# A change to a kernel

A Trainium2 kernel in raw Bass. Each change is traced through the code before it is run; then its result is given, and at the end why.

## The inputs

From the reference program:

~~~python
kernel_name = 'mk_adj_preln_d4_adj_r2_87f797'
~~~

The reference program's inputs, by name, type and shape:

~~~text
x: float32 [4096, 256]
adj: float32 [4096, 4096]
L0_gnn_weightr: float32 [256, 256]
L0_gnn_weightd: float32 [256, 256]
L0_gnn_bias: float32 [256]
L1_gnn_W1: float32 [512, 256]
L1_gnn_W2: float32 [512, 256]
L2_gnn_W: float32 [256, 256]
L2_gnn_b: float32 [256]
L3_gnn_W: float32 [256, 256]
L3_gnn_a: float32 [512, 1]
L3_gnn_wtrans: float32 [512, 256]
~~~

## The kernel

This version passes the check below. Parts that the changes do not touch are left out, as marked.

~~~python
import concourse.bass as bass
from concourse import mybir
from contextlib import ExitStack
P = 128
def gnn_stack(nc, x_in, adj_t, adj, w_gcn, b_gcn, w_conv1, w_conv2, w_gcn2, b_gcn2,
              w_att_t, a_att, w_trans, out):
    f32, f16, bf16, u8, i32 = (mybir.dt.float32, mybir.dt.float16, mybir.dt.bfloat16,
                               mybir.dt.uint8, mybir.dt.int32)
    ALU, ACT, AX = mybir.AluOpType, mybir.ActivationFunctionType, mybir.AxisListType
    N, F = x_in.shape
    NT = N // P
    CH = 512
    NC = N // CH
    TPC = CH // P
    FB = F // P
    PANELS = 2
    GROUPS = NT // PANELS
    STAGES = 4
    QW = 1024
    NQ = N // QW
    HALF = N // 2
    YW = F + 1
    RING = 8
    EPS = 1e-5
    SC = 2048.0
    BIG = 3e38
    EVACS = [2, 2, 2, 1]
    KB = [4, 4, 4, 2]
    WQ = 4
    xs = nc.dram_tensor("x_spill", (N, F), f32).ap()
    hs = nc.dram_tensor("h_spill", (N, F), f32).ap()
    def chunk_rows(t, c):
        return t.rearrange("(c t p) f -> c p t f", p=P, t=TPC)[c, :, :, :]
    ctx = ExitStack()
    with ctx:
        def sb(name, shape, dt):
            return ctx.enter_context(nc.sbuf_tensor(name, shape, dt))
        def sem(name):
            return ctx.enter_context(nc.semaphore(name))
        Y_WORDS = NT * 2 * YW
        big = sb("big", [P, Y_WORDS + NT * CH], f32)
        feat = sb("feat", [P, NT * F], f32)
        work = sb("work", [P, 10240], f32)
        def words(t, lo, n):
            return t[:, lo:lo + n]
        adj8 = words(big, 0, N * NT // 4).bitcast(u8).rearrange("p (j n) -> p j n", j=NT)
        feat32 = feat[:, :].rearrange("p (j f) -> p j f", j=NT)
        parts = feat[:, :].bitcast(f16).rearrange("p (j h f) -> p j h f", j=NT, h=2)
        T_sb = words(work, 0, 2048).rearrange("p (k n) -> p k n", k=4)
        stage = words(work, 2048, 2048).bitcast(bf16).rearrange("p (s j n) -> p s j n", s=STAGES, j=PANELS)
        h_ring = words(work, 4096, 2048).bitcast(f16).rearrange("p (s t h f) -> p s t h f", s=2, t=TPC, h=2)
        g_ring = words(work, 4096, 2048).rearrange("p (s t f) -> p s t f", s=2, t=TPC)
# ... lines 53 to 56 left out
        hs32 = words(work, 9216 + 2 * F, 2 * F).rearrange("p (s f) -> p s f", s=2)
        quarter = words(work, 0, NQ * QW).rearrange("p (q n) -> p q n", q=NQ)
        quarter16 = words(work, 8192, QW).bitcast(bf16).rearrange("p (s n) -> p s n", s=2)
        Yb = words(big, 0, Y_WORDS).rearrange("p (j s f) -> p j s f", j=NT, s=2)
        mask = words(big, Y_WORDS, NT * CH).rearrange("p (j n) -> p j n", j=NT)
        wt_sb = words(work, 8192, 1024).rearrange("p (k f) -> p k f", k=FB)
        t_row = words(work, 0, 4096)
        E = words(work, 4096, RING * CH).rearrange("p (s n) -> p s n", s=RING)
        R = words(work, 8192, 2 * TPC * F).rearrange("p (s t f) -> p s t f", s=2, t=TPC)
        rows = words(feat, 0, 2 * HALF).rearrange("p (s n) -> p s n", s=2)
        AB = words(feat, 4096, WQ * CH).rearrange("p (q n) -> p q n", q=WQ)
# ... lines 68 to 98 left out
        sc = sb("sc", [P, 16], f32)
        g_own, g_all, g_pow, g_scale, g_inv = (sc[:, k:k + 1] for k in range(5))
        v_hi, v_lo, v_rng, v_r, v_R, v_c1, v_c2, v_nR = (sc[:, k:k + 1] for k in range(5, 13))
        vext = sb("vext", [P, 2, NC], f32)
        hsum = sb("hsum", [P, FB, NC], f32)
        hsum1 = sb("hsum1", [P, FB], f32)
        ps = ctx.enter_context(nc.psum_tensor("ps", [P, 8, 512], f32))
        def out_slot(t):
            return ps[:, 6 + t // 2, (t % 2) * F:(t % 2 + 1) * F]
        quarter_in = [sem(f"quarter_in{q}") for q in range(NQ)]
        small_in, weights_in = sem("small_in"), sem("weights_in")
        x_in_s = [sem(f"x_in{s}") for s in range(2)]
        parts_in = [sem(f"parts_in{c}") for c in range(NC)]
        x_out = [sem(f"x_out{s}") for s in range(2)]
        h_out = [sem(f"h_out{s}") for s in range(2)]
        memset_done, consts_ready = sem("memset_done"), sem("consts_ready")
        cast8_done, cast16_done = sem("cast8_done"), sem("cast16_done")
        deg_used, deg_done = sem("deg_used"), sem("deg_done")
        lncol_ready, h0_done = sem("lncol_ready"), sem("h0_done")
# ... lines 118 to 120 left out
        scaled_ready, hi_split, split_done = sem("scaled_ready"), sem("hi_split"), sem("split_done")
        panel_ready, group_done = sem("panel_ready"), sem("group_done")
        ht1_ready, evac_done, out_ready = sem("ht1_ready"), sem("evac_done"), sem("out_ready")
        out_used = [sem(f"out_used{l}") for l in range(4)]
        hs_ready, hi_ready, post_done = sem("hs_ready"), sem("hi_ready"), sem("post_done")
        gown_ready, gall_ready = sem("gown_ready"), sem("gall_ready")
        ht_ready, ht_evac, ht_used, ht_summed = sem("ht_ready"), sem("ht_evac"), sem("ht_used"), sem("ht_summed")
        y_ps_ready, y_evac, uv_ready, cols_ready = sem("y_ps_ready"), sem("y_evac"), sem("uv_ready"), sem("cols_ready")
# ... lines 129 to 138 left out
        x3_in, fin_ready, fin_out = sem("x3_in"), sem("fin_ready"), sem("fin_out")
        def wait(eng, s, v):
            if not isinstance(v, int) or v > 0:
                eng.wait_ge(s, v)
        block = ctx.enter_context(nc.Block())
        LG = NC * GROUPS
        EVAC_BASE = [NC * sum(EVACS[:l]) for l in range(5)]
        X_USES = {0: 1, 2: 2, 3: 3}
        X_STORES = {0: 0, 2: 1, 3: 2}
        HI_BASE = {0: 0, 2: NT, 3: 2 * NT}
        W_NEEDED = [32, 48, 64, 96, 128]
        H = NC // 2
        @block.sync
        def _(sp):
            def load_quarter(j, q):
                sp.dma_start(quarter[:, q, :], adj_t.rearrange("(j p) (q n) -> j q p n", p=P, q=NQ)[j, q, :, :])\
                  .then_inc(quarter_in[q], 16)
            def load_x(src, c, s):
                sp.dma_start(x_ring[:, s, :, :], chunk_rows(src, c)).then_inc(x_in_s[s], 16)
            def load_weights(l):
                src = [w_gcn, w_conv1, w_conv2, w_gcn2][l]
                sp.dma_start(w_sb[:, 0:KB[l], :], src.rearrange("(k p) f -> p k f", p=P)).then_inc(weights_in, 16)
                if l in (0, 3):
                    sp.dma_start(bias_row, (b_gcn if l == 0 else b_gcn2).partition_broadcast(P)).then_inc(weights_in, 16)
            load_x(x_in, 0, 0)
            for q in range(NQ):
                load_quarter(0, q)
            load_x(x_in, 1, 1)
            sp.dma_start(w3t_sb[:, :, :], w_att_t.rearrange("(k p) f -> p k f", p=P)).then_inc(small_in, 16)
            sp.dma_start(a_sb[:, :, :], a_att.rearrange("(k p) f -> p k f", p=P)).then_inc(small_in, 16)
            def panels(c, s, last):
                for t in range(TPC):
                    if last and t == TPC - 1:
                        continue
                    for q in range(NQ):
                        sp.wait_ge(cast8_done, (c * TPC + t) * NQ + q + 1)
                        sp.wait_ge(cast16_done, (c * TPC + t) * NQ + q + 1)
                        load_quarter(c * TPC + t + 1, q)
            with sp.Fori(0, H - 1) as r:
                for s in range(2):
                    panels(2 * r + s, s, False)
                    sp.wait_ge(h0_done, (2 * r + s + 1) * TPC)
                    load_x(x_in, 2 * r + s + 2, s)
# ... lines 182 to 187 left out
            def reload(l, c):
                sp.wait_ge(group_done, l * LG + (NC - 1) * GROUPS + (c + 1) * TPC // PANELS)
                sp.wait_ge(h_out[c % 2], 16 * (l * H + c // 2 + 1))
                sp.dma_start(feat32[:, c * TPC:(c + 1) * TPC, :], chunk_rows(hs, c)).then_inc(parts_in[c], 16)
            for l in range(4):
                nxt = {0: None, 1: (2, xs), 2: (3, xs), 3: None}[l]
                def store(c, s):
                    sp.wait_ge(post_done, l * NC + c + 1)
                    if l != 1:
                        sp.dma_start(chunk_rows(xs, c), x_ring[:, s, :, :]).then_inc(x_out[s], 16)
                    sp.dma_start(chunk_rows(hs, c), g_ring[:, s, :, :]).then_inc(h_out[s], 16)
                def refill(c, s, cc):
                    sp.wait_ge(x_out[s], 16 * (X_STORES[l] * H + cc + 1))
                    load_x(x_in if l == 0 else xs, c + 2, s)
                with sp.Fori(0, H - 1) as r:
                    for s in range(2):
                        store(2 * r + s, s)
# ... lines 205 to 222 left out
            for s in range(2):
                sp.dma_start(wt_sb[:, :, s * F:(s + 1) * F],
                             w_trans[s * F:(s + 1) * F, :].rearrange("(k p) f -> p k f", p=P)).then_inc(weights_in, 16)
            def load_mask(c, g):
                src = adj_t.rearrange("(g t p) (c n) -> g c p t n", p=P, t=TPC, n=CH)
                sp.dma_start(mask[:, g * TPC:(g + 1) * TPC, :], src[g, c, :, :, :]).then_inc(mask_in[g], 16)
            def load_row(i, h):
                sp.dma_start(rows[:, h, :], adj.rearrange("(i p) (h n) -> i h p n", p=P, h=2)[i, h, :, :])\
                  .then_inc(row_in[h], 16)
            sp.wait_ge(panel_ready, 4 * LG)
            for g in range(NC):
                load_mask(0, g)
            sp.wait_ge(ht_ready, NC)
            for h in range(2):
                load_row(0, h)
            def chunk_rows_loads(i0):
                for t in range(1, TPC):
                    for h in range(2):
                        sp.wait_ge(row_used, (i0 + t - 1) * 4 + 2 * h + 2)
                        load_row(i0 + t, h)
            chunk_rows_loads(0)
            def att_loads(c):
                for h in range(2):
                    sp.wait_ge(row_used, (c + 1) * TPC * 4 - 4 + 2 * h + 2)
                    load_row((c + 1) * TPC, h)
                chunk_rows_loads((c + 1) * TPC)
                for g in range(NC):
                    sp.wait_ge(lin_ready, c * 2 * NT + (NT + (g + 1) * TPC))
                    load_mask(c + 1, g)
            with sp.Fori(0, NC - 1) as c:
                att_loads(c)
            for s in range(2):
                sp.wait_ge(x_out[s], 16 * 3 * H)
                sp.wait_ge(h_out[s], 16 * 4 * H)
        @block.gpsimd
        def _(pool):
            nc.gpsimd.memset(strip[:, :, :], 0.0).then_inc(memset_done, 1)
            nc.gpsimd.memset(ident32[:, :], 0.0).then_inc(memset_done, 1)
            nc.gpsimd.memset(ones16[:, :], 1.0).then_inc(consts_ready, 1)
            pool.wait_ge(memset_done, 2)
            eye = strip[:, 4:8, :]
            nc.gpsimd.affine_select(out=eye, in_=eye, compare_op=ALU.not_equal, fill=1.0, base=0,
                                    pattern=[[0, 4], [-1, P]], channel_multiplier=1).then_inc(consts_ready, 1)
            nc.gpsimd.affine_select(out=ident32[:, :], in_=ident32[:, :], compare_op=ALU.not_equal, fill=1.0,
                                    base=0, pattern=[[-1, P]], channel_multiplier=1).then_inc(consts_ready, 1)
            pool.wait_ge(cast8_done, NT * NQ)
            pool.wait_ge(cast16_done, NT * NQ)
            def stage_group(n, c, g):
                wait(pool, group_done, n - STAGES + 1)
                nc.gpsimd.tensor_copy(stage[:, g % STAGES, :, :],
                                      adj8[:, g * PANELS:(g + 1) * PANELS, bass.ts(c, CH)]).then_inc(panel_ready, 1)
            for l in range(4):
                for g in range(GROUPS):
                    if l == 2 and g == STAGES:
                        pool.wait_ge(gown_ready, 1)
                        nc.gpsimd.partition_all_reduce(g_all, g_own, P, bass.bass_isa.ReduceOp.max
                                                       ).then_inc(gall_ready, 1)
                    stage_group(l * LG + g, 0, g)
                with pool.Fori(1, NC) as c:
                    for g in range(GROUPS):
                        stage_group(c * GROUPS + (l * LG + g), c, g)
            pool.wait_ge(panel_ready, 4 * LG)
            nc.gpsimd.memset(Yb[:, :, :, F:YW], 1.0).then_inc(ones_set, 1)
            pool.wait_ge(my_ready, 1)
            K = 4
            with pool.Fori(0, NC) as c:
                k = [0]
                def link(ins):
                    k[0] += 1
                    ins.then_inc(pool_step, 1)
                    pool.wait_ge(pool_step, c * K + k[0])
                D, M = R[:, 0, :, :], R[:, 1, :, :]
                pool.wait_ge(att_evac, c * 2 * TPC + 2 * TPC)
                link(nc.gpsimd.tensor_tensor(D, D, M, ALU.add))
                link(nc.gpsimd.tensor_tensor(M, mean_y.rearrange("p (a f) -> p a f", a=1).to_broadcast([P, TPC, F]),
                                             lone[:, bass.ds(c * TPC, TPC)].rearrange("p (t a) -> p t a", a=1)
                                             .to_broadcast([P, TPC, F]), ALU.mult))
                nc.gpsimd.tensor_tensor(D, D, M, ALU.add).then_inc(elu_in, 1)
                pool.wait_ge(x3_in, c * 16 + 16)
                link(nc.gpsimd.tensor_tensor(x3, x3, ones16[:, 0:1].rearrange("p (t a) -> p t a", a=1)
                                             .to_broadcast([P, TPC, F]), ALU.subtract))
                pool.wait_ge(elu_out, c + 1)
                link(nc.gpsimd.tensor_tensor(D, D, x3, ALU.add))
                nc.gpsimd.tensor_tensor(D, D, M, ALU.add).then_inc(fin_ready, 1)
        @block.scalar
        def _(act):
            def copy(out_, in_, **kw):
                return nc.scalar.activation(out_, in_, ACT.Copy, **kw)
            def std_of(n, out_=std, in_=var_e):
                act.wait_ge(var_ready, n)
                nc.scalar.activation(out_, in_, ACT.Sqrt).then_inc(std_ready, 1)
            def load_chunk(c, s):
                for t in range(TPC):
                    for q in range(NQ):
                        act.wait_ge(quarter_in[q], (c * TPC + t) * 16 + 16)
                        wait(act, deg_used, (c * TPC + t) * NQ + (q - 1))
                        copy(quarter16[:, q % 2, :], quarter[:, q, :]).then_inc(cast16_done, 1)
                std_of(c + 1)
                act.wait_ge(lncol_ready, c + 1)
                for t in range(TPC):
                    nc.scalar.activation(feat32[:, bass.ds(c * TPC + t, 1), :], x_ring[:, s, t:t + 1, :], ACT.Relu,
                                         bias=shift_c[:, t:t + 1], scale=scale_c[:, t:t + 1]).then_inc(h0_done, 1)
            load_chunk(0, 0)
            load_chunk(1, 1)
            with act.Fori(1, H) as r:
                for s in range(2):
                    load_chunk(r * 2 + s, s)
            std_of(NC + 1, deg_std, deg1)
            act.wait_ge(wa_ps_ready, 1)
            copy(wa_sb[:, :, :], ps[:, 7, 0:2 * FB].rearrange("p (k s) -> p k s", s=2)).then_inc(wa_ready, 1)
            def split_his(base):
                with act.Fori(0, NT // 2) as r:
                    for t in range(2):
                        act.wait_ge(scaled_ready, r * 2 + (base + t + 1))
                        copy(parts[:, bass.ds(r * 2 + t, 1), 0, :], hs32[:, t:t + 1, :]).then_inc(hi_split, 1)
            for l in range(4):
                if l in (0, 2):
                    split_his(0 if l == 0 else NT)
                def evac(c, e, s):
                    if e == 0:
                        wait(act, out_ready, c * TPC + l * NT)
                    if l in (1, 2) and e == 0:
                        act.wait_ge(ht1_ready, c + (NC * (l - 1) + 1))
                        bank = 4
                    else:
                        half = GROUPS // 2 if (l == 0 and e == 0) else GROUPS
                        act.wait_ge(group_done, c * GROUPS + (l * LG + half))
                        bank = 2 * e if l == 0 else 2 * s
                    copy(T_sb[:, 2 * e:2 * e + 2, :], ps[:, bank:bank + 2, :]).then_inc(evac_done, 1)
                def post(c, s, cc):
                    wait(act, h_out[s], cc * 16 + 16 * H * l)
                    if l != 1:
                        std_of(c + (NC + 2 + NC * {0: 0, 2: 1, 3: 2}[l]))
                    for t in range(TPC):
                        if l == 1:
                            act.wait_ge(out_ready, c * TPC + (NT + (t | 1) + 1))
                            nc.scalar.activation(g_ring[:, s, t, :], out_slot(t), ACT.Relu, scale=1.0 / SC)\
                              .then_inc(out_used[1], 1)
                        else:
                            act.wait_ge(hs_ready, c * TPC + (HI_BASE[l] + t + 1))
                            nc.scalar.activation(h_ring[:, s, t, 0, :], hs32[:, t % 2, :], ACT.Relu)\
                              .then_inc(hi_ready, 1)
                def chunk(c, s, cc_prev):
                    evac(c, 0, s)
                    if cc_prev is not None:
                        post(c - 1, 1 - s, cc_prev)
                    if EVACS[l] == 2:
                        evac(c, 1, s)
                chunk(0, 0, None)
                chunk(1, 1, 0)
                chunk(2, 0, 0)
                with act.Fori(1, H - 1) as r:
                    chunk(r * 2 + 1, 1, r)
                    chunk(r * 2 + 2, 0, r)
                chunk(NC - 1, 1, H - 1)
                post(NC - 1, 1, H - 1)
            def ht_copy(c):
                act.wait_ge(ht_ready, c + 1)
                wait(act, ht_used, c - 1)
                wait(act, ht_summed, c - 1)
                k = 2 * (c % 2)
                copy(T_sb[:, k:k + 2, :], ps[:, k:k + 2, :]).then_inc(ht_evac, 1)
            act.wait_ge(panel_ready, 4 * LG)
            ht_copy(0)
            for c in range(NC):
                if c + 1 < NC:
                    ht_copy(c + 1)
                for t in range(TPC):
                    act.wait_ge(y_ps_ready, c * TPC + t + 1)
                    copy(Yb[:, c * TPC + t, :, 0:F], ps[:, 4 + t % 2, :].rearrange("p (s f) -> p s f", s=2),
                         scale=1.0 / SC).then_inc(y_evac, 1)
            for c in range(NC):
                act.wait_ge(vb_ps_ready, c + 1)
                copy(t_row[:, c * CH:(c + 1) * CH], ps[:, c % 2, :]).then_inc(vb_evac, 1)
            def rows_copy(s, n):
                act.wait_ge(ab_ps_ready, n)
                copy(AB[:, 2 * s:2 * s + 2, :], ps[:, 4 * s:4 * s + 2, :]).then_inc(ab_ready, 1)
            def averages(c, s):
                act.wait_ge(rz_ready, c * 2 + (s + 1))
                if s == 0:
                    wait(act, fin_out, c * 16)
                else:
                    wait(act, fin_ready, c)
                for t in range(TPC):
                    nc.scalar.activation(R[:, s, t, :], ps[:, 4 * s + t, 0:F], ACT.Copy, scale=rz[:, s, t:t + 1])\
                      .then_inc(att_evac, 1)
            def elu_exp(c):
                D, M = R[:, 0, :, :], R[:, 1, :, :]
                act.wait_ge(elu_in, c + 1)
                nc.scalar.activation(M, D, ACT.Relu, scale=-1.0).then_inc(neg_ready, 1)
                nc.scalar.activation(D, D, ACT.Relu)
                act.wait_ge(neg_ready, c + 1)
                nc.scalar.activation(M, M, ACT.Exp, scale=-1.0).then_inc(elu_out, 1)
            def store_result(c):
                act.wait_ge(fin_ready, c + 1)
                act.dma_start(chunk_rows(out, c), R[:, 0, :, :]).then_inc(fin_out, 16)
            def load_x3(c):
                act.dma_start(x3, chunk_rows(xs, c)).then_inc(x3_in, 16)
            def mask_exponents(c, g):
                act.wait_ge(mask_in[g], c * 16 + 16)
                m = mask[:, g * TPC:(g + 1) * TPC, :]
                copy(m, m, scale=BIG, bias=-BIG).then_inc(mask_ready, 1)
            def att_chunk(c, first, last):
                for s in range(2):
                    for j in range(NT):
                        act.wait_ge(lin_ready, c * 2 * NT + (s * NT + j + 1))
                        nc.scalar.activation(E[:, j % RING, :], E[:, j % RING, :], ACT.Exp, bias=v_2[:, s, j:j + 1])\
                          .then_inc(p_ready, 1)
                        if s == 0 and j % TPC == 0 and j // TPC + 1 < NC:
                            mask_exponents(c, j // TPC + 1)
                        if s == 1 and j == NT - 1 and not last:
                            mask_exponents(c + 1, 0)
                        if s == 0:
                            if j == 9 and not first:
                                averages(c - 1, 1)
                            if j == 14:
                                wait(act, lin_ready, c * 2 * NT)
                                rows_copy(1, c * 2 + 2)
                            if j == 22 and not first:
                                elu_exp(c - 1)
                            if j == 28 and not first:
                                store_result(c - 1)
                                load_x3(c)
                        else:
                            if j == 9:
                                averages(c, 0)
                            if j == 30 and not last:
                                rows_copy(0, c * 2 + 3)
            act.wait_ge(cols_ready, 1)
            mask_exponents(0, 0)
            load_x3(0)
            rows_copy(0, 1)
            att_chunk(0, True, False)
            with act.Fori(1, NC - 1) as c:
                att_chunk(c, False, False)
            att_chunk(NC - 1, False, True)
            averages(NC - 1, 1)
            elu_exp(NC - 1)
# ... lines 461 to 463 left out
        def _(dve):
            steps = [0]
            class Chain:
                def __init__(self, turn, per_turn):
                    self.turn, self.per_turn, self.k = turn, per_turn, 0
                def link(self, ins):
                    self.k += 1
                    ins.then_inc(dve_step, 1)
                    dve.wait_ge(dve_step, self.turn * self.per_turn + (steps[0] + self.k))
                def end(self, turns):
                    assert self.k == self.per_turn or turns == 1
                    steps[0] += self.k * turns
            def mean_and_variance(t, link):
                link(nc.vector.bn_aggr(mv[:, t, :], stat[:, t, :]))
            def last_variance(link):
                t = TPC - 1
                nc.vector.tensor_scalar(var_e[:, 0:t], var_c[:, 0:t], EPS, None, ALU.add)
                mean_and_variance(t, link)
                nc.vector.tensor_scalar(var_e[:, t:TPC], var_c[:, t:TPC], EPS, None, ALU.add).then_inc(var_ready, 1)
            def one_over_root(n, value, root, est, link):
                dve.wait_ge(std_ready, n)
                link(nc.vector.reciprocal(est, root))
                link(nc.vector.tensor_tensor(root, est, est, ALU.mult))
                link(nc.vector.tensor_tensor(root, root, value, ALU.mult))
                link(nc.vector.tensor_scalar(root, root, -0.5, 1.5, ALU.mult, ALU.add))
                return root
            def load_chunk(c, s, cc, ch):
                for t in range(TPC):
                    for q in range(NQ):
                        dve.wait_ge(quarter_in[q], (c * TPC + t) * 16 + 16)
                        nc.vector.tensor_copy(adj8[:, bass.ds(c * TPC + t, 1), q * QW:(q + 1) * QW],
                                              quarter[:, q:q + 1, :]).then_inc(cast8_done, 1)
                    if t > 0:
                        mean_and_variance(t - 1, ch.link)
                    else:
                        dve.wait_ge(x_in_s[s], cc * 16 + 16)
                    ch.link(nc.vector.bn_stats(stat[:, t, :], x_ring[:, s, t, :]))
                last_variance(ch.link)
                left = one_over_root(c + 1, var_e, std, rough, ch.link)
                wait(dve, h0_done, c * TPC)
                ch.link(nc.vector.tensor_tensor(scale_c, rough, left, ALU.mult))
                nc.vector.scalar_tensor_tensor(shift_c, mean_c, -1.0, scale_c, ALU.mult, ALU.mult)\
# ... lines 506 to 510 left out
            ch.end(1)
            with dve.Fori(0, H - 1) as r:
                ch = Chain(r, PER0)
                for s in range(2):
# ... lines 515 to 517 left out
            dve.wait_ge(deg_done, 1)
            ch.link(nc.vector.tensor_scalar(dsc[:, :], ps[:, 6, 0:NT], 1.0, None, ALU.add))
            nc.vector.tensor_scalar(lone[:, :], dsc[:, :], 1.0, None, ALU.is_equal)
            nc.vector.tensor_scalar(deg1, dsc[:, :], 1e-30, None, ALU.max).then_inc(var_ready, 1)
            left = one_over_root(NC + 1, deg1, deg_std, fac[:, :], ch.link)
            ch.link(nc.vector.tensor_tensor(fac[:, :], fac[:, :], left, ALU.mult))
            ch.link(nc.vector.scalar_tensor_tensor(dinv[:, :], dsc[:, :], 0.0, fac[:, :], ALU.is_gt, ALU.mult))
            ch.link(nc.vector.tensor_scalar(fac[:, :], dinv[:, :], SC, None, ALU.mult))
            ch.link(nc.vector.tensor_scalar(dsc[:, :], dinv[:, :], 1.0 / SC, None, ALU.mult))
            ch.end(1)
            def split(base, column):
                def turn(r, first):
                    for t in range(2):
                        if not first:
                            dve.wait_ge(split_done, r * 2 + (base + t - 1))
                        nc.vector.tensor_scalar(hs32[:, t:t + 1, :], feat32[:, bass.ds(r * 2 + t, 1), :],
                                                column(r * 2 + t), None, ALU.mult).then_inc(scaled_ready, 1)
                    for t in range(2):
                        dve.wait_ge(hi_split, r * 2 + (base + t + 1))
                        nc.vector.tensor_tensor(parts[:, bass.ds(r * 2 + t, 1), 1, :], hs32[:, t:t + 1, :],
                                                parts[:, bass.ds(r * 2 + t, 1), 0, :], ALU.subtract)\
                          .then_inc(split_done, 1)
                turn(0, True)
                with dve.Fori(1, NT // 2) as r:
                    turn(r, False)
            for l in range(4):
                if l == 0:
                    dve.wait_ge(h0_done, NT)
                    split(0, lambda j: fac[:, bass.ds(j, 1)])
                if l == 2:
                    ch = Chain(0, 0)
                    dve.wait_ge(post_done, 2 * NC)
                    ch.link(nc.vector.tensor_reduce(g_own, gmax[:, :], AX.X, ALU.max))
                    nc.vector.tensor_scalar(g_own, g_own, 1e-30, None, ALU.max).then_inc(gown_ready, 1)
                    dve.wait_ge(gall_ready, 1)
                    ch.link(nc.vector.tensor_scalar(g_pow.bitcast(i32), g_all.bitcast(i32), 0x7F800000, None,
                                                    ALU.bitwise_and))
                    ch.link(nc.vector.reciprocal(g_scale, g_pow))
                    ch.link(nc.vector.tensor_scalar(g_inv, g_pow, 2.0 ** -14, None, ALU.mult))
                    ch.link(nc.vector.tensor_scalar(g_scale, g_scale, 2.0 ** 14, None, ALU.mult))
                    ch.end(1)
                    for c in range(NC):
# ... lines 560 to 563 left out
                PER = {0: 5 * TPC + 5, 1: 0, 2: 4 * TPC + 5, 3: 4 * TPC + 5}[l] * 2
                def post(c, s, cc, ch):
                    i0 = c * TPC
                    if l == 1:
                        for t in range(TPC):
                            dve.wait_ge(out_used[1], i0 + (t + 1))
                            ins = nc.vector.tensor_reduce(gmax[:, bass.ds(i0 + t, 1)], g_ring[:, s, t, :], AX.X, ALU.max)
                        ins.then_inc(post_done, 1)
                        return
                    dve.wait_ge(x_in_s[s], cc * 16 + 16 * (X_USES[l] * H + 1))
                    for t in range(TPC):
                        x_t, y_t, o_t = x_ring[:, s, t, :], y_tmp, out_slot(t)
                        dve.wait_ge(out_ready, i0 + (NT * l + (t | 1) + 1))
                        if l == 2:
                            nc.vector.tensor_scalar(y_t, o_t, g_inv, 0.0, ALU.mult, ALU.max).then_inc(out_used[l], 1)
                        else:
                            nc.vector.scalar_tensor_tensor(y_t, o_t, dsc[:, bass.ds(i0 + t, 1)], bias_row,
                                                           ALU.mult, ALU.add).then_inc(out_used[l], 1)
                        if t > 0:
                            mean_and_variance(t - 1, ch.link)
                        dve.wait_ge(out_used[l], i0 + (t + 1))
                        if l == 0:
                            ch.link(nc.vector.scalar_tensor_tensor(y_t, y_t, 0.01, y_t, ALU.mult, ALU.max))
                        if l == 3:
                            ch.link(nc.vector.scalar_tensor_tensor(x_t, y_t, 0.0, x_t, ALU.max, ALU.add))
                        else:
                            ch.link(nc.vector.tensor_tensor(x_t, y_t, x_t, ALU.add))
                        ch.link(nc.vector.bn_stats(stat[:, t, :], x_t))
                    last_variance(ch.link)
                    left = one_over_root(c + (NC + 2 + HI_BASE[l] // TPC), var_e, std, rough, ch.link)
                    ch.link(nc.vector.scalar_tensor_tensor(scale_c, rough, SC, left, ALU.mult, ALU.mult))
                    if l == 2:
                        ch.link(nc.vector.tensor_tensor(scale_c, scale_c, dinv[:, bass.ds(i0, TPC)], ALU.mult))
                    ch.link(nc.vector.scalar_tensor_tensor(shift_c, mean_c, -1.0, scale_c, ALU.mult, ALU.mult))
                    def scaled(t):
                        wait(dve, hi_ready, i0 + (HI_BASE[l] + t - 1))
                        nc.vector.tensor_scalar(hs32[:, t % 2, :], x_ring[:, s, t, :], scale_c[:, t:t + 1],
                                                shift_c[:, t:t + 1], ALU.mult, ALU.add).then_inc(hs_ready, 1)
                    scaled(0)
                    for t in range(TPC):
                        if t + 1 < TPC:
                            scaled(t + 1)
                        dve.wait_ge(hi_ready, i0 + (HI_BASE[l] + t + 1))
                        lo = nc.vector.scalar_tensor_tensor(h_ring[:, s, t, 1, :], hs32[:, t % 2, :], 0.0,
                                                            h_ring[:, s, t, 0, :], ALU.max, ALU.subtract)
                        if t + 1 < TPC:
                            ch.link(lo)
                    lo.then_inc(post_done, 1)
                if l == 2:
                    PER += 2
                ch = Chain(0, PER)
                for s in range(2):
                    post(s, s, 0, ch)
                ch.end(1)
                with dve.Fori(0, H - 1) as r:
                    ch = Chain(r, PER)
                    for s in range(2):
                        post(r * 2 + (2 + s), s, r + 1, ch)
                ch.end(H - 1)
            for c in range(NC):
# ... lines 624 to 630 left out
            nc.vector.tensor_scalar(uv_sb[:, :, :], ps[:, 7, 0:2 * NT].rearrange("p (j s) -> p j s", s=2),
                                    1.0 / SC, None, ALU.mult).then_inc(uv_ready, 1)
            dve.wait_ge(uv_ready, 1)
            nc.vector.tensor_copy(u_col, uv_sb[:, :, 0])
            for s in range(2):
                sign = 1.0 - 2.0 * s
                nc.vector.tensor_scalar(v_8[:, s, :], uv_sb[:, :, 1], 0.8 * sign, None, ALU.mult)
                ins = nc.vector.tensor_scalar(v_2[:, s, :], uv_sb[:, :, 1], 0.2 * sign, None, ALU.mult)
            ins.then_inc(cols_ready, 1)
            dve.wait_ge(my_ps_ready, 1)
            ch.link(nc.vector.tensor_scalar(mean_y, ps[:, 6, 0:F], 1.0 / (SC * N), None, ALU.mult))
            nc.vector.scalar_tensor_tensor(mean_y, ps[:, 6, F:2 * F], -1.0 / (SC * N), mean_y, ALU.mult, ALU.add)\
              .then_inc(my_ready, 1)
            for c in range(NC):
                dve.wait_ge(vb_evac, c + 1)
                nc.vector.tensor_reduce(vext[:, 0, c:c + 1], t_row[:, c * CH:(c + 1) * CH], AX.X, ALU.max)
                ins = nc.vector.tensor_reduce(vext[:, 1, c:c + 1], t_row[:, c * CH:(c + 1) * CH], AX.X, ALU.min)
            ch.link(ins)
            nc.vector.tensor_reduce(v_hi, vext[:, 0, :], AX.X, ALU.max)
            ch.link(nc.vector.tensor_reduce(v_lo, vext[:, 1, :], AX.X, ALU.min))
            ch.link(nc.vector.tensor_tensor(v_rng, v_hi, v_lo, ALU.subtract))
            ch.link(nc.vector.tensor_scalar(v_rng, v_rng, 1e-30, None, ALU.max))
            nc.vector.tensor_scalar(v_R, v_rng, 2.0, None, ALU.mult)
            nc.vector.tensor_scalar(v_nR, v_rng, -2.0, None, ALU.mult)
            ch.link(nc.vector.reciprocal(v_r, v_rng))
# ... lines 656 to 660 left out
            def extreme(t, h, low):
                if not low:
                    nc.vector.tensor_tensor_reduce(out=junk, in0=rows[:, h, :], in1=t_row[:, h * HALF:(h + 1) * HALF],
                                                   scale=1.0, scalar=0.0, op0=ALU.mult, op1=ALU.max,
                                                   accum_out=tmx[:, t, h:h + 1]).then_inc(row_used, 1)
                else:
                    nc.vector.tensor_tensor_reduce(out=junk, in0=rows[:, h, :], in1=t_row[:, h * HALF:(h + 1) * HALF],
                                                   scale=1.0, scalar=-1.0, op0=ALU.subtract, op1=ALU.max,
                                                   accum_out=tmn[:, t, h:h + 1]).then_inc(row_used, 1)
            def shifts(c, ch):
# ... lines 671 to 673 left out
                dve.wait_ge(row_used, c * 4 * TPC + 4 * TPC)
                dve.wait_ge(ab_ps_ready, c * 2) if not (isinstance(c, int) and c == 0) else None
                nc.vector.tensor_tensor(vM, tmx[:, :, 0:1].rearrange("p t a -> p a t"),
                                        tmx[:, :, 1:2].rearrange("p t a -> p a t"), ALU.max)
# ... lines 678 to 689 left out
            def reciprocals(c, s, ch):
                dve.wait_ge(p_used, c * 2 * NT + (s + 1) * NT)
                z = rz[:, s, :].rearrange("p (t a) -> p t a", a=1)
                ch.link(nc.vector.tensor_tensor(z, ps[:, 4 * s:4 * s + 4, F:YW],
                                                lone[:, bass.ds(c * TPC, TPC)].rearrange("p (t a) -> p t a", a=1),
                                                ALU.add))
                if s == 1:
                    ch.link(nc.vector.tensor_scalar(z, z, -1.0, None, ALU.mult))
                nc.vector.reciprocal(z, z).then_inc(rz_ready, 1)
            def att_chunk(c, ch, first, last):
                for s in range(2):
                    edge = ALU.max if s == 0 else ALU.min
# ... lines 702 to 731 left out
            for t in range(TPC):
                for h in range(2):
                    dve.wait_ge(row_in[h], t * 16 + 16)
                    wait(dve, row_used, 4 * t + 2 * h)
                    extreme(t, h, 0)
                    dve.wait_ge(row_used, 4 * t + 2 * h + 1)
# ... lines 738 to 751 left out
        def _(pe):
# ... lines 753 to 761 left out
            with pe.Fori(0, NT) as j:
                for q in range(NQ):
                    pe.wait_ge(cast16_done, j * NQ + (q + 1))
                    for b in range(QW // P):
                        t = q * (QW // P) + b
# ... lines 767 to 769 left out
            mm(ps[:, 6, 0:NT], strip[:, 0, :], strip[:, 0, 0:NT], start=False, stop=True,
               skip_group_check=True).then_inc(deg_done, 1)
            for l in range(4):
                def main(c, s, g, split_waits):
                    pe.wait_ge(panel_ready, c * GROUPS + (l * LG + g + 1))
                    for jj in range(PANELS):
                        j = g * PANELS + jj
                        if split_waits:
                            if l in (0, 2):
                                pe.wait_ge(split_done, (0 if l == 0 else NT) + j + 1)
                            elif j % TPC == 0:
                                pe.wait_ge(parts_in[j // TPC], 16 if l == 1 else 48)
                        if l == 0:
                            bank, fresh, end = (0, j == 0, j == NT // 2 - 1) if j < NT // 2 else (2, j == NT // 2, j == NT - 1)
                        else:
                            bank, fresh, end = 2 * s, j == 0, j == NT - 1
                        for f in range(FB):
                            for h in range(2):
                                ins = mm(ps[:, bank + f, :], parts[:, j, h, f * P:(f + 1) * P],
                                         stage[:, g % STAGES, jj, :], start=(fresh and h == 0),
                                         stop=(end and h == 1), skip_group_check=True)
                    ins.then_inc(group_done, 1)
                def own_tiles(c, bank, eye_slot, fresh):
                    for t in range(TPC):
                        for f in range(FB):
                            for h in range(2):
                                ins = mm(ps[:, bank + f, t * P:(t + 1) * P],
                                         parts[:, bass.ds(c * TPC + t, 1), h, f * P:(f + 1) * P].rearrange("p a f -> p (a f)"),
                                         strip[:, bass.ds(eye_slot, 1), :].rearrange("p a f -> p (a f)"),
                                         start=(fresh and h == 0), stop=(fresh and h == 1), skip_group_check=True)
                    return ins
                def project(c, prev_layer):
                    pe.wait_ge(evac_done, c * EVACS[l] + (EVAC_BASE[l] + EVACS[l]))
                    for t in range(TPC):
                        if not prev_layer:
                            pe.wait_ge(out_used[l], c * TPC + ((t | 1) - TPC + 1))
                        elif l > 0:
                            pe.wait_ge(out_used[l - 1], NT)
                        for k in range(KB[l]):
                            ins = mm(out_slot(t), T_sb[:, k, t * P:(t + 1) * P], w_sb[:, k, :],
                                     start=(k == 0), stop=(k == KB[l] - 1), skip_group_check=True)
                        ins.then_inc(out_ready, 1)
                def chunk(c, s, first, prev):
                    if l == 0:
                        if not first:
                            pe.wait_ge(evac_done, c * 2 - 1)
                    elif not first:
                        if l in (1, 2):
                            pe.wait_ge(evac_done, c * 2 + (EVAC_BASE[l] - 1))
                        if not (isinstance(c, int) and c < 2):
                            pe.wait_ge(evac_done, c * EVACS[l] + (EVAC_BASE[l] - EVACS[l]))
                    for g in range(GROUPS // 2):
                        main(c, s, g, first)
                        if g == TPC // PANELS - 1:
                            if l == 0:
                                own_tiles(c, 0, c + 4, False)
                            if l in (1, 2):
                                own_tiles(c, 4, 4, True).then_inc(ht1_ready, 1)
                            if l == 3:
                                own_tiles(c, 2 * s, 4, False)
                    if prev is not None:
                        project(c - 1, prev)
                    if l == 0 and not first:
                        pe.wait_ge(evac_done, c * 2)
                    for g in range(GROUPS // 2, GROUPS):
                        main(c, s, g, first)
                        if l == 0 and g == GROUPS // 2:
                            own_tiles(c, 2, c, False)
# ... lines 838 to 846 left out
            def transposed(c):
                pe.wait_ge(parts_in[c], 64)
                if c >= 2:
                    pe.wait_ge(ht_evac, c - 1)
                k = 2 * (c % 2)
                for t in range(TPC):
                    for f in range(FB):
                        for h in range(2):
                            ins = mm(ps[:, k + f, t * P:(t + 1) * P], parts[:, c * TPC + t, h, f * P:(f + 1) * P],
                                     ident16, start=(h == 0), stop=(h == 1), skip_group_check=True)
                ins.then_inc(ht_ready, 1)
# ... lines 858 to 880 left out
            def spread(out_, column):
                return mm(out_, column.to_broadcast([P, P]), ident32[:, :], start=True, stop=True,
                          skip_group_check=True)
# ... lines 884 to 895 left out
            def spread_rows(s, c):
                pe.wait_ge(cc_ready, c + 1)
                if not (isinstance(c, int) and c == 0):
                    pe.wait_ge(att_evac, c * 2 * TPC + TPC * (s - 1))
                for q in range(2):
                    for t in range(TPC):
                        ins = spread(ps[:, 4 * s + q, t * P:(t + 1) * P], ccol[:, 2 * s + q, t:t + 1])
                ins.then_inc(ab_ps_ready, 1)
            def att_chunk(c, last):
                for s in range(2):
                    pe.wait_ge(ab_ready, c * 2 + (s + 1))
# ... lines 907 to 924 left out
def kernel(x, adj, L0_gnn_weightr, L0_gnn_weightd, L0_gnn_bias, L1_gnn_W1, L1_gnn_W2, L2_gnn_W, L2_gnn_b,
# ... lines 926 to 930 left out
    F = x.shape[1]
# ... lines 932 to 946 left out
    args = [nc.dram_tensor(f"in_{n}", a.shape, mybir.dt.from_np(a.dtype), kind="ExternalInput").ap()
            for n, a in arrays.items()]
    out = nc.dram_tensor("out", x.shape, mybir.dt.float32, kind="ExternalOutput").ap()
# ... lines 950 to 953 left out
~~~

## The check

Each version is built for the chip and then run in the instruction-level simulator with its race detector on. The run must end, and the outputs must be finite and agree with the reference within bounds. A version can fail by a data race, a semaphore race, a deadlock, NaN or inf, wrong values, a read of memory that it has not written, or a refusal by the build. The simulator fills memory that was never written with NaN and refuses most reads of bytes that still belong to an earlier tile. The race detector takes semaphore waits and drains, with what follows from them, as order. Queue order serves between TensorE's matmuls and transposes, except in the row-tile case below; on another engine it does not order a compute instruction's write after an earlier compute instruction's read, whatever the distance. It also counts as data races, when nothing orders them, two engines on one PSUM bank and 32-partition quadrant, reads included; two matmuls from different row tiles of one tiling mode into one bank and quadrant; and two Pool instructions in which different Q7 cores both read or both write the same 16 partitions, the cores being counted from each operand's start partition. A wait on an engine's compute instruction covers its earlier compute instructions. Most reads of SBUF or PSUM bytes last written under another tensor's name are refused, padding included.

## Change 1, to the kernel above

~~~diff
--- before.py
+++ after.py
@@ -265,22 +265,8 @@
                                     pattern=[[0, 4], [-1, P]], channel_multiplier=1).then_inc(consts_ready, 1)
             nc.gpsimd.affine_select(out=ident32[:, :], in_=ident32[:, :], compare_op=ALU.not_equal, fill=1.0,
                                     base=0, pattern=[[-1, P]], channel_multiplier=1).then_inc(consts_ready, 1)
-            pool.wait_ge(cast8_done, NT * NQ)
-            pool.wait_ge(cast16_done, NT * NQ)
-            def stage_group(n, c, g):
-                wait(pool, group_done, n - STAGES + 1)
-                nc.gpsimd.tensor_copy(stage[:, g % STAGES, :, :],
-                                      adj8[:, g * PANELS:(g + 1) * PANELS, bass.ts(c, CH)]).then_inc(panel_ready, 1)
-            for l in range(4):
-                for g in range(GROUPS):
-                    if l == 2 and g == STAGES:
-                        pool.wait_ge(gown_ready, 1)
-                        nc.gpsimd.partition_all_reduce(g_all, g_own, P, bass.bass_isa.ReduceOp.max
-                                                       ).then_inc(gall_ready, 1)
-                    stage_group(l * LG + g, 0, g)
-                with pool.Fori(1, NC) as c:
-                    for g in range(GROUPS):
-                        stage_group(c * GROUPS + (l * LG + g), c, g)
+            pool.wait_ge(gown_ready, 1)
+            nc.gpsimd.partition_all_reduce(g_all, g_own, P, bass.bass_isa.ReduceOp.max).then_inc(gall_ready, 1)
             pool.wait_ge(panel_ready, 4 * LG)
             nc.gpsimd.memset(Yb[:, :, :, F:YW], 1.0).then_inc(ones_set, 1)
             pool.wait_ge(my_ready, 1)
@@ -338,6 +324,12 @@
             for l in range(4):
                 if l in (0, 2):
                     split_his(0 if l == 0 else NT)
+                def stage_groups(c, lo, hi):
+                    for g in range(lo, hi):
+                        n = c * GROUPS + (l * LG + g)
+                        wait(act, group_done, n - (STAGES - 1))
+                        copy(stage[:, g % STAGES, :, :],
+                             adj8[:, g * PANELS:(g + 1) * PANELS, bass.ts(c, CH)]).then_inc(panel_ready, 1)
                 def evac(c, e, s):
                     if e == 0:
                         wait(act, out_ready, c * TPC + l * NT)
@@ -349,11 +341,13 @@
                         act.wait_ge(group_done, c * GROUPS + (l * LG + half))
                         bank = 2 * e if l == 0 else 2 * s
                     copy(T_sb[:, 2 * e:2 * e + 2, :], ps[:, bank:bank + 2, :]).then_inc(evac_done, 1)
-                def post(c, s, cc):
-                    wait(act, h_out[s], cc * 16 + 16 * H * l)
+                def post_std(c):
                     if l != 1:
-                        std_of(c + (NC + 2 + NC * {0: 0, 2: 1, 3: 2}[l]))
-                    for t in range(TPC):
+                        std_of(c + (NC + 2 + HI_BASE[l] // TPC))
+                def post(c, s, cc, tiles):
+                    if tiles[0] == 0:
+                        wait(act, h_out[s], cc * 16 + 16 * H * l)
+                    for t in tiles:
                         if l == 1:
                             act.wait_ge(out_ready, c * TPC + (NT + (t | 1) + 1))
                             nc.scalar.activation(g_ring[:, s, t, :], out_slot(t), ACT.Relu, scale=1.0 / SC)\
@@ -362,10 +356,23 @@
                             act.wait_ge(hs_ready, c * TPC + (HI_BASE[l] + t + 1))
                             nc.scalar.activation(h_ring[:, s, t, 0, :], hs32[:, t % 2, :], ACT.Relu)\
                               .then_inc(hi_ready, 1)
-                def chunk(c, s, cc_prev):
+                def chunk(c, s, cc_prev, last=False):
+                    if isinstance(c, int) and c == 0:
+                        stage_groups(0, 0, 4)
+                    stage_groups(c, 4, 12)
                     evac(c, 0, s)
+                    stage_groups(c, 12, 14)
                     if cc_prev is not None:
-                        post(c - 1, 1 - s, cc_prev)
+                        post_std(c - 1)
+                    stage_groups(c, 14, 16)
+                    if cc_prev is not None:
+                        post(c - 1, 1 - s, cc_prev, (0, 1))
+                    if not last:
+                        stage_groups(c + 1, 0, 2)
+                    if cc_prev is not None:
+                        post(c - 1, 1 - s, cc_prev, (2, 3))
+                    if not last:
+                        stage_groups(c + 1, 2, 4)
                     if EVACS[l] == 2:
                         evac(c, 1, s)
                 chunk(0, 0, None)
@@ -374,8 +381,9 @@
                 with act.Fori(1, H - 1) as r:
                     chunk(r * 2 + 1, 1, r)
                     chunk(r * 2 + 2, 0, r)
-                chunk(NC - 1, 1, H - 1)
-                post(NC - 1, 1, H - 1)
+                chunk(NC - 1, 1, H - 1, last=True)
+                post_std(NC - 1)
+                post(NC - 1, 1, H - 1, range(TPC))
             def ht_copy(c):
                 act.wait_ge(ht_ready, c + 1)
                 wait(act, ht_used, c - 1)
~~~

### Trace

1. The diff, in order.
 - Pool hunk: drops the waits on `cast8_done` and `cast16_done`, all of `stage_group` (reads `adj8`, writes `stage`, increments `panel_ready`) and its loops. `partition_all_reduce` stays, behind `gown_ready`.
 - Scalar, `stage_groups(c, lo, hi)`: the same copy as an activation Copy, waiting on `group_done`, incrementing `panel_ready`.
 - Scalar, `post` is split: `post_std(c)` takes the `var_ready`/`std_ready` part, and `post(c, s, cc, tiles)` takes the tiles.
 - Scalar, `chunk`: staging calls 0-4, 4-12, 12-14, 14-16, then 0-2 and 2-4 of chunk c+1, placed around `evac` and `post`.
 - Scalar, end of layer: `last=True`, then `post_std` and `post` over all tiles.

2. Sizes. `t_row` has 4096 words and is cut into NC chunks of 512, so N=4096, NT=32, NC=8, GROUPS=16, LG=128, NQ=4, H=4. With `YW = F + 1` and two projections per 512-wide bank, F=256 and FB=2. No buffer is added, so space does not change.

3. Operand legality of the new Copy. Input is `adj8`, [128, 2, 512] u8 in SBUF; output is `stage`, [128, 2, 512] bf16 in SBUF. Neither is in PSUM, so the 4-byte write rule does not apply, and a 1-byte operand may start anywhere. `bass.ts(c, CH)` takes an int or a loop expression such as `r * 2 + 1`, as `bass.ds` does in `load_chunk`. `HI_BASE[l] // TPC` gives 0, 8, 16 for l = 0, 2, 3, equal to the old `NC * {0: 0, 2: 1, 3: 2}[l]`; key 1 is guarded by `l != 1`.

4. Do the removed waits leave `adj8` or the old bytes of `stage` unordered? `adj8` is written by VectorE. ScalarE runs `std_of(NC + 1, deg_std, deg1)` before any staging, and the `var_ready` increment it awaits sits on a VectorE instruction later than every cast, so that covers the `adj8` writes. `stage` is words 2048-4095 of `work`, which overlay quarters 2 and 3. VectorE's reads of those quarters are covered by the same wait. ScalarE's own reads reach it too: PE waits on `cast16_done` for every j and q, then raises `deg_done`; VectorE waits on `deg_done` before that `var_ready`; ScalarE waits on `var_ready`. The quarter DMAs landed before the casts. Closed by that chain.

5. Slot reuse. For group number n the new wait is `group_done` >= n-3, the same as `n - STAGES + 1`. Group n-4, the previous user of slot g % 4, is then finished on PE. n=4 waits for 1; n=127 waits for 124. `panel_ready` is still raised by one engine, in order. No race here.

6. Does the in-order ScalarE queue block in layer 0? Chunk 0: groups 0-3 staged freely; groups 4-11 wait for `group_done` 1..8, which needs PE groups 0-7, all staged by then. `evac(0, 0, 0)` has `half = GROUPS // 2`, so it waits for 8: met. Groups 12-15 wait for 9..12, needing PE groups 8-11, already staged. Groups 0-3 of chunk 1 wait for 13..16, needing groups 12-15, staged. `evac(0, 1, 0)` waits for 16: met.

7. Layer 0, middle chunk c=3. `evac(3, 0, 1)` also waits for `out_ready` 12, which needs `project(2)`. PE calls it after groups 0-7 of chunk 3, and it waits for `evac_done` 6, raised at the end of ScalarE's chunk 2. `post_std(2)` needs VectorE's `post(2)`, which needs `out_ready` for chunk 2 and the `hi_ready` of chunk 1, posted during ScalarE's chunk 2. Tiles 0,1 then 2,3 keep the `hs_ready`/`hi_ready` handshake, since VectorE's `scaled(2)` needs only one `hi_ready` of the chunk. Layer 0 moves on, the last chunk included: its staging of 4-15 precedes `evac(7, 1, 1)`, and `last=True` drops chunk 8. The projection of chunk 7 lies in lines left out; nothing here changes it.

8. Layers 1 and 2. `evac(c, 0, s)` takes the branch `if l in (1, 2) and e == 0`, waiting for `ht1_ready`, raised by PE after group 1. It needs no staging beyond 11. `out_ready` for c*4 needs `project(c-1)`, after group 7; in layer 1 that project needs `out_used[1]` of chunk c-2, which ScalarE posted in its chunk c-1. `evac(c, 1, s)` waits for all 16 groups, but comes after groups 12-15 are staged. In layer 2 the Pool reduction needs only `gown_ready`, which follows `post_done` of layer 1; `split_his(NT)` then runs before staging and itself waits on VectorE only. These two layers close.

9. Layer 3, `chunk(0, 0, None)`. `EVACS[3]` is 1, so the only evacuation is `evac(0, 0, 0)`. It is not in `(1, 2)`, so the else branch runs: `half = GROUPS // 2 if (l == 0 and e == 0) else GROUPS` gives 16, because l is 3. ScalarE then executes `act.wait_ge(group_done, c * GROUPS + (l * LG + half))` with value 0 + 384 + 16 = 400.

10. What has been staged by then? `stage_groups(0, 0, 4)` and `stage_groups(c, 4, 12)`: groups 0-11, `panel_ready` = 384 + 12 = 396. Groups 12-13 come from `stage_groups(c, 12, 14)`, which stands after `evac(c, 0, s)` in the same queue. PE's `main(0, 0, 12, ...)` waits for `panel_ready` >= 0*16 + 384 + 12 + 1 = 397. PE finishes groups 0-11, so `group_done` stops at 396.

11. Is there another producer of `panel_ready`, or any other route past the wait? The Pool producer was deleted by the first hunk; Pool now waits for `panel_ready` 512 and gives nothing. In the printed lines only `main` raises `group_done`, and only `stage_groups` raises `panel_ready`. ScalarE needs 400 from PE and PE needs 397 from ScalarE. In the old code Pool staged ahead on its own queue, so the same evacuation wait was harmless. Here the cycle is closed on every schedule.

12. Does anything fail before it? The moved `std_of` now precedes the `h_out` wait; `std` is still written only after `var_ready` and read after `std_ready`. The remaining reorderings in layers 0-2 were closed in steps 4 to 8, and values there stay the same, since 0/1 adjacency copies exactly into bf16.

13. Weighing: the only fault is the circular wait between ScalarE's layer 3 evacuation (400) and PE's group 12 (397), met at chunk 0 of layer 3 with certainty. The forecast is a deadlock.

Verdict before the run: it deadlocks (chance of passing: 2 in 100).

### Result

The version deadlocked.

~~~text
DeadlockException: Deadlock detected!
simulate(): machine quiescent with 21 timeline(s) still parked — deadlock:
  core 0 I-1008: parked on SemWait { wait: SyncWait { sync_type: semaphore, id: 136, ant_name: Some("panel_ready"), wait_mode: sem_ge_imm, wait_value: Some(512), wait_reg: None }, receive_overhead_ns: 35 }
  core 0 I-12312: parked on SemWait { wait: SyncWait { sync_type: semaphore, id: 136, ant_name: Some("panel_ready"), wait_mode: sem_ge_imm, wait_value: Some(397), wait_reg: None }, receive_overhead_ns: 12 }
  core 0 I-15143: parked on SemWait { wait: SyncWait { sync_type: semaphore, id: 147, ant_name: Some("post_done"), wait_mode: sem_ge_reg, wait_value: None, wait_reg: Some("SP_tmp_735") }, receive_overhead_ns: 0 }
  core 0 I-2945: parked on SemWait { wait: SyncWait { sync_type: semaphore, id: 137, ant_name: Some("group_done"), wait_mode: sem_ge_imm, wait_value: Some(400), wait_reg: None }, receive_overhead_ns: 8 }
[cut]
~~~

## Trying a fix

Steps 9 to 11 found this fault: I-12312, parked on `panel_ready` 397, is PE's group 12 of layer 3, and I-2945, on `group_done` 400, is ScalarE's `evac(0, 0, 0)`. The 512 wait is downstream. Groups 12-15 must be staged before a whole-chunk evacuation.

~~~diff
--- before.py
+++ after.py
@@ -361,9 +361,12 @@
                         stage_groups(0, 0, 4)
                     stage_groups(c, 4, 12)
-                    evac(c, 0, s)
+                    if EVACS[l] == 2:
+                        evac(c, 0, s)
                     stage_groups(c, 12, 14)
                     if cc_prev is not None:
                         post_std(c - 1)
                     stage_groups(c, 14, 16)
+                    if EVACS[l] == 1:
+                        evac(c, 0, s)
                     if cc_prev is not None:
                         post(c - 1, 1 - s, cc_prev, (0, 1))
~~~

In layer 3 groups 12-15 now wait only for `group_done` 9..12 of their chunk, so PE reaches 16 and the evacuation passes. `post_std(c - 1)` now precedes it, but needs only `project(c - 1)`, whose `evac_done` came in the previous ScalarE chunk. Counts and the orders of layers 0-2 stay. The remaining risk is a race in left-out lines or in the attention phase that the deadlock hid; a pass is likely. Chance of passing: 88 in 100.

The patched version passed the check.

The pass confirms that the layer 3 cycle was the only fault the check finds; the patched version was not run on a chip. The patch cures it. Layer 3's evacuation now also waits behind `post_std(c - 1)`; staging 12-15 ahead of the old place would avoid that. "Needs only `project(c - 1)`" is false: VectorE's `post` also waits for `x_in_s` and, through earlier chunks, `hi_ready`, all met.

## Why change 1 failed

The rule comes from the code: a queue may not wait for work whose input it issues later itself. `EVACS[3]` is 1, so layer 3's first evacuation is a whole-chunk one. Before the change Pool staged on its own queue, so that wait could be met.

A chip would hang too (not run): the Trainium skill's page on hangs names an unsatisfiable set of semaphore waits as a usual cause.

The trace in hindsight. The forecast of the trace was right. Step 9 decided it by taking the else branch for l = 3, and step 10 by counting what is staged before that wait. The runs bear out that layers 0 to 2 get through, as steps 6 to 8 argued. Steps 4 and 8 touch code partly left out (the degree matmuls, the layer 2 lead-in), but the layer 3 cycle does not rest on them, and the patched version passed without a change there.

To carry over. When a producer moves from its own queue into the queue of an engine that also waits for the consumer, evaluate every such wait for each layer's constants and check that every input it needs from that same queue is issued before it.
